# A change to a kernel

A Trainium2 kernel in raw Bass. Each change is traced through the code before it is run; then its result is given, and at the end why.

## The inputs

From the reference program:

~~~python
kernel_name = 'mk_prb_d1_jaxref_r4_b561d4'
_drawn_inputs = setup_inputs
def setup_inputs(seed: int=0):
    np.random.seed(seed)
    _w = jnp.asarray
    def _L0_attn_setup():
        import jax, jax.numpy as jnp
        import numpy as np
        D_MODEL = 512
        NUM_HEADS = 16
        DK = D_MODEL // NUM_HEADS
        key = jax.random.key(seed)
        kx, kq, kk, kv, ko = jax.random.split(key, 5)
        s = 1.0 / np.sqrt(D_MODEL)
        return {'x': jax.random.normal(kx, (4, 512, D_MODEL), dtype=jnp.float32), 'Wq': jax.random.normal(kq, (D_MODEL, D_MODEL), dtype=jnp.float32) * s, 'Wk': jax.random.normal(kk, (D_MODEL, D_MODEL), dtype=jnp.float32) * s, 'Wv': jax.random.normal(kv, (D_MODEL, D_MODEL), dtype=jnp.float32) * s, 'Wo': jax.random.normal(ko, (D_MODEL, D_MODEL), dtype=jnp.float32) * s}
    _L0_attn_in = _L0_attn_setup()
    def _L0_ffn_setup():
        import jax, jax.numpy as jnp
        import numpy as np
        B, S, H, I = (1, 64, 512, 1536)
        def _quantized_matmul(x, w, scale):
            wq = w.astype(jnp.float8_e4m3fn).astype(x.dtype)
            y = jnp.einsum('bsi,io->bso', x, wq)
            return y * scale
        key = jax.random.key(seed)
        ks = jax.random.split(key, 7)
        return {'x': jax.random.normal(ks[0], (B, S, H), dtype=jnp.float32), 'gate_w': jax.random.normal(ks[1], (H, I), dtype=jnp.float32) * 0.02, 'up_w': jax.random.normal(ks[2], (H, I), dtype=jnp.float32) * 0.02, 'down_w': jax.random.normal(ks[3], (I, H), dtype=jnp.float32) * 0.02, 'gate_scale': jax.random.uniform(ks[4], (I,), dtype=jnp.float32, minval=0.5, maxval=1.5), 'up_scale': jax.random.uniform(ks[5], (I,), dtype=jnp.float32, minval=0.5, maxval=1.5), 'down_scale': jax.random.uniform(ks[6], (H,), dtype=jnp.float32, minval=0.5, maxval=1.5)}
    _L0_ffn_in = _L0_ffn_setup()
    _d = {'L0_attn_x': _L0_attn_in['x'], 'L0_attn_Wq': _L0_attn_in['Wq'], 'L0_attn_Wk': _L0_attn_in['Wk'], 'L0_attn_Wv': _L0_attn_in['Wv'], 'L0_attn_Wo': _L0_attn_in['Wo'], 'L0_ffn_gate_w': _L0_ffn_in['gate_w'], 'L0_ffn_up_w': _L0_ffn_in['up_w'], 'L0_ffn_down_w': _L0_ffn_in['down_w'], 'L0_ffn_gate_scale': _L0_ffn_in['gate_scale'], 'L0_ffn_up_scale': _L0_ffn_in['up_scale'], 'L0_ffn_down_scale': _L0_ffn_in['down_scale']}
    _x0 = _d['L0_attn_x']
    _d['L0_attn_x'] = jax.random.normal(jax.random.fold_in(jax.random.key(seed), 1), (4, 1024, 512), dtype=_x0.dtype)
    del _x0
    return _d
def setup_inputs(seed=0):
    import zlib
    import numpy as np
    out = dict(_drawn_inputs(seed))
    spreads = {}
    factors = {}
    for name, (base, spread) in spreads.items():
        noise = np.random.default_rng([zlib.crc32(name.encode()), seed]).standard_normal(out[name].shape)
        drawn = base * np.exp(spread * noise) if base else spread * noise
        out[name] = jnp.asarray(drawn.astype(out[name].dtype))
    for name, factor in factors.items():
        out[name] = (out[name] * factor).astype(out[name].dtype)
    return out
~~~

## The kernel

This version passes the check below. Parts that the changes do not touch are left out, as marked.

~~~python
from contextlib import ExitStack
import concourse.bass as bass
from concourse import mybir
F32 = mybir.dt.float32
F16 = mybir.dt.float16
BF16 = mybir.dt.bfloat16
I32 = mybir.dt.int32
U32 = mybir.dt.uint32
ALU = mybir.AluOpType
ACT = mybir.ActivationFunctionType
AX = mybir.AxisListType
ds = bass.ds
P = 128
B, S, D = 4, 1024, 512
H, DK = 16, 32
INNER = 1536
KC = D // P
FC = INNER // P
NH = B * H
# ... lines 20 to 22 left out
QB = S // P
VE = 2 * DK + 2
VN = 2 * DK + 1
HI, LO = 0, 1
TERMS = ((HI, HI), (HI, LO), (LO, HI))
# ... lines 28 to 34 left out
HEADS_PER_IT = 4
NIT = NH // HEADS_PER_IT
LAG = S // (2 * P)
FT = 2 * P
# ... lines 39 to 55 left out
ROWS = (6, 7)
# ... lines 57 to 59 left out
NM, NE = len(M_UNITS), len(E_UNITS)
UNIT_WIDTH = [sum(w for _, _, w in pieces) for pieces in E_UNITS]
# ... lines 62 to 74 left out
POOL_LOW = (1, 2, 4)
DVE_LOW = tuple(u for u in range(NE) if u not in POOL_LOW)
RING = 5
# ... lines 78 to 90 left out
PV_STEP = {1: (0, 1), 2: (2,), 3: (3,), 5: (7,), 6: (6,), 7: (5,), 8: (4,)}
FIRST_ROW, LAST_ROW = (0, 7), (3, 4)
ROW_STEP = {6: 0, 15: 1, 24: 2, 32: 3}
DOWN_STEP = {0: [(0, 0), (0, 1)], 1: [(0, 2)], 2: [(0, 3)], 3: [(0, 4)], 4: [(0, 5)],
             9: [(1, 0), (1, 1)], 10: [(1, 2)], 11: [(1, 3)], 12: [(1, 4)], 13: [(1, 5)]}
DOWN_PIECES = 6
ADD_DOWN_STEP = {5: 0, 14: 1}
GATE_STEP = {4: 0, 6: 1, 8: 2, 14: 3, 16: 4, 18: 5, 22: 6, 23: 7, 25: 8, 27: 9, 31: 10, 33: 11}
UP_STEP = {5: 0, 7: 1, 13: 2, 15: 3, 17: 4, 18: 5, 22: 6, 24: 7, 26: 8, 27: 9, 31: 10, 34: 11}
TANH_STEP = {k + 1: f for k, f in UP_STEP.items()}
SWIGLU_STEP = {k + 2: f for k, f in UP_STEP.items()}
FUSE_STEP = {**{k + 3: f // 2 for k, f in UP_STEP.items() if f > 1 and f % 2 == 1}, 15: 0}
# ... lines 103 to 108 stand in the diff
    if k + STEPS in table and it > 0:
        found.append((table[k + STEPS], it - 1))
    return found
def of_head(table, n, u):
    found = [(table[u], n)] if u in table else []
    if u + U in table and n > 0:
        found.append((table[u + U], n - 1))
    return found
def wait(eng, sem, value):
    if value > 0:
        eng.wait_ge(sem, value)
class Rows:
    pass
def load_head(sp, rows, n, i):
    for dst, dram, parts in ((rows.q_st[i], rows.q_dram, (HI, LO, HI)), (rows.k_st[i], rows.k_dram, (HI, HI, LO))):
        for r, w in enumerate(parts):
            sp.dma_start(dst[r * DK:(r + 1) * DK, :], dram[w, ds(n, 1)].rearrange("a d t -> (a d) t")
# ... lines 126 to 132 left out
def maxima_scores(nc, pe, rows, banks, m, i, units):
    part = slice(0, 3 * DK)
    for u in units:
        blk, k0, w = M_UNITS[u]
        wait(pe, rows.m_red, NM * m + u + 1 - len(banks))
        nc.tensor.matmul(banks[u % len(banks)][:, 0:w], rows.q_st[i][part, blk * P:(blk + 1) * P],
                         rows.k_st[i][part, k0:k0 + w], start=True, stop=True).then_inc(rows.m_mm, 1)
def row_maxima(nc, dve, rows, banks, m, par, units):
    mx = rows.mx[par]
    for u in units:
# ... lines 143 to 148 left out
        src = banks[u % len(banks)][:, 0:w]
        at = mx[:, i:i + 1]
        if k0 + w == (i + 1) * P:
# ... lines 152 to 154 left out
            ins = nc.vector.tensor_tensor_reduce(
                out=rows.junk[u % 2][:, 0:w], in0=src, in1=rows.mask[:, 512 - w:512], scale=1.0,
                scalar=at if k0 else MASKED, op0=ALU.add, op1=ALU.max, accum_out=at)
        else:
            dve.wait_ge(rows.m_mm, NM * m + u + 1)
            ins = nc.vector.tensor_reduce(at, src, AX.X, ALU.max)
# ... lines 161 to 172 left out
def turn_maxima(nc, pe, rows, misc, ident, m):
    pe.wait_ge(rows.m_lo, m + 1)
    nc.tensor.transpose(misc[0:2 * MB, 0:P // 2].bitcast(F16), rows.m_part[:, :], ident[:, :]).then_inc(rows.mt_mm, 1)
def copy_row(nc, dve, rows, misc, m, i, last_use):
    dve.wait_ge(rows.mt_mm, m + 1)
    wait(dve, rows.row_loaded[(i + 2) % 4], 16 * last_use)
    nc.vector.tensor_copy(rows.m_row[i % 2][:, :], misc[0:2 * MB, 0:P // 2].bitcast(F16)).then_inc(rows.mt_copied, 1)
def prepare(nc, x, weights, ffn, scales, xn_dram, keep, rows, bank):
    wo_t, wg8, wu8, wd8, ident, s_exp, s_neg, c_out, half_gs, c_ff, ds_row = (
        keep[n] for n in ("wo_t", "wg8", "wu8", "wd8", "ident", "s_exp", "s_neg", "c_out", "half_gs", "c_ff", "ds_row"))
# ... lines 183 to 186 left out
    DCOL = D // NT
# ... lines 188 to 190 left out
    with ExitStack() as ctx:
        def sb(name, shape, dt):
            return ctx.enter_context(nc.sbuf_tensor(name, shape, dt))
        def sem(name):
            return ctx.enter_context(nc.semaphore(name))
        w_raw = [keep["shared"][:, :].rearrange("p (k d) -> p k d", k=KC)]
        w_raw += [sb(f"w_raw{m}", [P, KC, D], F32) for m in (1, 2)]
        w_part = [sb(f"w_part{i}", [P, 2, KC, D], F16) for i in range(2)]
        w_t = [sb(f"w_t{m}", [P, 2, KC, D], F16) for m in range(3)] + [wo_t]
        w_max = sb("w_max", [P, 4], F32)
        room = keep["res"][:, :, :].rearrange("p a d -> p (a d)")
        v_st = room[:, 0:H * NB * VE // 2].bitcast(F16).rearrange("p (h k e) -> p h k e", h=H, k=NB)
# ... lines 203 to 208 left out
        x_in = sb("x_in", [P, NB, D], F32)
        xn = sb("xn", [P, NB, D], F32)
        x_part = sb("x_part", [P, 2, KC, NB, P], F16)
        x_t = [sb(f"x_t{i}", [P, 2, KC, TILE], F16) for i in range(2)]
# ... lines 213 to 218 left out
        qk_st = [sb(f"qk_st{i}", [P, 2, TILE], F16) for i in range(8)]
# ... lines 220 to 274 left out
        early_banks = (bank[0], bank[1], bank[6], bank[7])
        @block.sync
        def _(sp):
# ... lines 278 to 292 left out
            def tile(t, par):
# ... lines 294 to 303 left out
                for c in range(8):
                    if (t, c) in HEADS_LOADED:
                        n = HEADS_LOADED[t, c]
                        for i in (0, KC):
# ... lines 308 to 314 left out
                    if (t, c) == (NT - 1, 5):
# ... lines 316 to 318 left out
                        sp.dma_start(keep["shared"][:, 0:KC * FT].bitcast(F16).rearrange("p (k t) -> p k t", t=FT),
                                     xn_dram[0:1].rearrange("a p w k t -> p (a w k) t")).then_inc(keep["xt_loaded"], 16)
                    dst = (q_dram if c < 4 else k_dram).rearrange(
                        "w (b c a) d (u t) -> b u c (a d) w t", b=B, c=KC, u=2)
                    sp.wait_ge(lo_done, 12 * t + c + 1)
                    sp.dma_start(dst[ds(t // 2, 1), ds(t % 2, 1), c % 4].rearrange("b u p w t -> p (b u w) t"),
# ... lines 325 to 340 left out
        def _(pool):
            nc.gpsimd.memset(ones[:, :], 1.0).then_inc(ones_ready, 1)
            nc.gpsimd.memset(ident[:, :], 0.0).then_inc(ident_zero, 1)
            pool.wait_ge(ident_zero, 1)
            nc.gpsimd.affine_select(out=ident[:, :], in_=ident[:, :], compare_op=ALU.not_equal, fill=1.0, base=0,
# ... lines 346 to 367 left out
            def x_low(t):
                pool.wait_ge(xhi_done, t + 1)
                pool.wait_ge(xt_mm, 4)
                wait(pool, x_turned[LO], 16 * (t - 1))
                for i in range(NB):
                    last = nc.gpsimd.tensor_tensor(x_part[:, LO, :, i, :], xn[:, i, :].rearrange("p (k f) -> p k f", f=P),
                                                   x_part[:, HI, :, i, :], ALU.subtract)
# ... lines 375 to 380 left out
        def wmax_bank(m):
            return bank[(2, 0, 5, 0)[m]][:, 0:P]
        def pair_of_pieces(n):
            return bank[(0, 1, 6, 7)[n]][:, :].bitcast(F16).rearrange("p (k o) -> p k o", k=2)
        @block.scalar
        def _(act):
            def x_high(t):
                act.wait_ge(xn_done, t + 1)
                wait(act, xt_mm, 4 * min(t, 1))
                wait(act, x_turned[HI], 16 * (t - 1))
                wait(act, xlo_done, t)
                nc.scalar.copy(x_part[:, HI, :, :, :].rearrange("p k i f -> p i k f"),
                               xn[:, :, :].rearrange("p i (k f) -> p i k f", f=P)).then_inc(xhi_done, 1)
            def copy_weights(m):
                for n in (0, 2):
                    act.wait_ge(wt_mm, 4 * m + n + 1)
                    nc.scalar.copy(w_t[m][:, n // 2, 0:2, :], pair_of_pieces(n)).then_inc(wt_act, 1)
            def weights_high(m):
                act.wait_ge(winv_done, m + 1)
                wait(act, wt_mm, 4 * (m - 1))
                nc.scalar.activation(w_part[m % 2][:, HI, :, :], w_raw[m % 3][:, :, :], ACT.Copy,
                                     scale=w_inv[:, m:m + 1]).then_inc(w_hi_done, 1)
            def copy_first_x():
                for n in (0, 2):
                    act.wait_ge(xt_mm, n + 1)
                    nc.scalar.copy(x_t[0][:, n // 2, 0:2, :], pair_of_pieces(n)).then_inc(xt_act, 1)
# ... lines 407 to 415 left out
            def load_scales():
# ... lines 417 to 420 left out
                act.dma_start(ds_row[:, :], down_s.rearrange("(a d) -> a d", a=1).broadcast_to([P, D])).then_inc(
# ... lines 422 to 433 left out
            def tile(t, par):
                for c in range(12):
# ... lines 436 to 440 left out
                    if c < 8:
                        wait(act, qk_stored[c], 16 * t)
                        nc.scalar.copy(qk_st[c][:, HI, :], bank[2 + c % 4][:, :]).then_inc(hi_done, 1)
                    else:
                        wait(act, v_stored, 16 * t)
                        nc.scalar.copy(v_st[:, :, c - 8, DK:2 * DK],
                                       bank[2 + c % 4][:, :].rearrange("p (h d) -> p h d", d=DK)).then_inc(hi_done, 1)
# ... lines 448 to 459 left out
        def _(dve):
# ... lines 461 to 488 left out
            def weights_max(m):
# ... lines 490 to 502 left out
                nc.vector.tensor_scalar(spread[:, m, :], ident[:, :], w_pow[:, at], None,
# ... lines 504 to 511 left out
            def weights_low(m):
                dve.wait_ge(w_hi_done, m + 1)
                nc.vector.scalar_tensor_tensor(w_part[m % 2][:, LO, :, :].rearrange("p c k -> p (c k)"),
                                               w_raw[m % 3][:, :, :].rearrange("p c k -> p (c k)"), w_inv[:, m:m + 1],
                                               w_part[m % 2][:, HI, :, :].rearrange("p c k -> p (c k)"),
# ... lines 517 to 523 left out
            def first_x_low():
                dve.wait_ge(xhi_done, 1)
                nc.vector.tensor_tensor(x_part[:, LO, :, :, :].rearrange("p k i f -> p i k f"),
                                        xn[:, :, :].rearrange("p i (k f) -> p i k f", f=P),
                                        x_part[:, HI, :, :, :].rearrange("p k i f -> p i k f"),
# ... lines 529 to 543 left out
            def magnitude(p):
                i, t = FF_PARTS[p]
                part = raw_part(i)
                dve.wait_ge(ffw_loaded[i], 16 * (t + 1))
                if i < 2:
                    nc.vector.tensor_reduce(ff_max[:, i, ds(t, 1)], part, AX.X, ALU.max,
                                            apply_absolute_value=True)
                wait(dve, rounded, p)
                nc.vector.tensor_scalar(cmag[:, :].bitcast(U32), part.bitcast(U32), EXP_BITS, None,
# ... lines 553 to 561 left out
            def take_step_off(p):
                i, t = FF_PARTS[p]
                dve.wait_ge(round_link, 3 * p + 3)
                mag, part = cmag[:, :], raw_part(i)
                if i < 2:
                    dst = (wg8, wu8)[i][:, :, :].rearrange("p k (h f) -> p (k h) f", h=2)[:, t, :]
                else:
                    dst = wd8[:, :, t * DCOL:(t + 1) * DCOL]
                    mag, part = mag.rearrange("p (c o) -> p c o", c=FC), part.rearrange("p (c o) -> p c o", c=FC)
                nc.vector.scalar_tensor_tensor(dst, mag, -1.5 * 2.0 ** -99, part, ALU.mult, ALU.add
                                               ).then_inc(rounded, 1)
            def feed_forward_maxima():
# ... lines 574 to 581 left out
                for i in range(4):
                    last = nc.vector.tensor_scalar(spread[:, i, :], ident[:, :], ff4g[:, i:i + 1], None, ALU.mult)
                last.then_inc(ffspread, 1)
            def feed_forward_factors():
                dve.wait_ge(ffmax_mm, 1)
                step(nc.vector.tensor_reduce(ff4g[:, :], bank[0][:, :].rearrange("p (n q) -> p n q", q=P), AX.X,
                                             ALU.max), 7)
                step(nc.vector.tensor_scalar(bound[:, 0:2], ff4g[:, 0:2], 2.0 ** -9, 1.125 * D, ALU.add, ALU.mult), 8)
# ... lines 590 to 623 left out
            def tile(t, par):
                plan = plan_of(t)
                for c in range(12):
# ... lines 627 to 632 left out
                    src = bank[2 + c % 4][:, :]
                    if c < 8:
                        nc.vector.tensor_tensor(qk_st[c][:, LO, :], src, qk_st[c][:, HI, :],
                                                ALU.subtract).then_inc(lo_done, 1)
                    else:
                        at = v_st[:, :, c - 8, :]
                        nc.vector.tensor_tensor(at[:, :, 0:DK], src.rearrange("p (h d) -> p h d", d=DK),
# ... lines 640 to 664 left out
                    if t >= NT - 2:
# ... lines 666 to 669 left out
                        if head == 1 and c == 1:
                            copy_row(nc, dve, rows, bank[7], 0, 0, 0)
            over_tiles(tile)
        @block.tensor
        def _(pe):
            def fill(n, block, signal):
                dst = pair_of_pieces(n)
                for k in range(2):
                    for i in range(4):
                        kc = 2 * (n % 2) + k
                        mm = nc.tensor.transpose(dst[:, k, i * P:(i + 1) * P],
                                                 block(n // 2, i, kc), ident[:, :])
                mm.then_inc(signal, 1)
            def turn_weights(m):
                for n in range(4):
# ... lines 685 to 689 left out
                    fill(n, lambda w, i, kc: w_part[m % 2][:, w, i, kc * P:(kc + 1) * P], wt_mm)
            def turn_first_x():
                for n in range(4):
                    pe.wait_ge(xhi_done if n < 2 else xlo_done, 1)
                    pe.wait_ge(wt_act if n % 2 == 0 else wt_dve, 1 + n // 2)
                    fill(n, lambda w, i, kc: x_part[:, w, kc, i, :], xt_mm)
# ... lines 696 to 698 left out
            def spread_ff_maxima():
                pe.wait_ge(rows.m_red, NM + (NM - 1) // len(early_banks) * len(early_banks) + 1)
                pe.wait_ge(ffspread, 1)
                nc.tensor.matmul(bank[0][:, :], ones[:, :], spread[:, :, :].rearrange("p n q -> p (n q)"), start=True,
# ... lines 703 to 708 left out
            def tile(t, par):
                for c in range(12):
# ... lines 711 to 724 left out
                    for wp, xp in TERMS:
                        for kc in range(KC):
                            if c < 8:
                                o = c % 4
                                lhs, rhs = w_t[c // 4][:, wp, kc, o * P:(o + 1) * P], x_t[par][:, xp, kc, :]
                            else:
                                i = c - 8
                                lhs, rhs = x_t[par][:, xp, kc, i * P:(i + 1) * P], w_t[2][:, wp, kc, :]
                            mm = nc.tensor.matmul(bank[2 + c % 4][:, :], lhs, rhs, start=first,
                                                  stop=((wp, xp) == TERMS[-1] and kc == KC - 1))
                            first = False
                    mm.then_inc(proj_mm, 1)
# ... lines 737 to 740 left out
                    if t >= NT - 2:
# ... lines 742 to 746 left out
                        if head == 1 and c == 0:
                            turn_maxima(nc, pe, rows, bank[7], ident, 0)
# ... lines 749 to 752 left out
def attend(nc, x, out, xn_dram, keep, rows, pair, bank):
    wo_t, wg8, wu8, wd8, ident, s_exp, s_neg, c_out, half_gs, c_ff, ds_row = (
        keep[n] for n in ("wo_t", "wg8", "wu8", "wd8", "ident", "s_exp", "s_neg", "c_out", "half_gs", "c_ff", "ds_row"))
    x_v = x.rearrange("b (i p) d -> (b i) p d", p=P)
    out_v = out.rearrange("b (i p) d -> (b i) p d", p=P)
    with ExitStack() as ctx:
        def sb(name, shape, dt):
            return ctx.enter_context(nc.sbuf_tensor(name, shape, dt))
        def sem(name):
            return ctx.enter_context(nc.semaphore(name))
        rows.q_st.append(sb("q_st3", [3 * DK + 2, S], F16))
        rows.k_st.append(sb("k_st3", [3 * DK + 2, S], F16))
        for i in (2, 3):
            rows.v_sb.append(sb(f"v_sb{i}", [P, QB, VE], F16))
        q_st, k_st, v_sb = rows.q_st, rows.k_st, rows.v_sb
        p32 = [sb(f"p32_{i}", [P, 512], F32) for i in range(RING)]
        probs = [sb(f"probs{i}", [P, 2, sum(UNIT_WIDTH)], F16) for i in range(2)]
        row32 = [sb(f"row32_{i}", [P, (ROWS[i] + 1) * P], F32) for i in range(2)]
        row16 = [sb(f"row16_{i}", [P, 2 * (ROWS[i] + 1) * P], F16) for i in range(2)]
        p_t = sb("p_t", [P, PT_SIZE], F16)
# ... lines 773 to 778 left out
        attn = sb("attn", [P, 2, QB, D], F32)
        a_part = sb("a_part", [P, 2, D], F16)
        a_t = sb("a_t", [P, 2, KC, P], F16)
        xt = keep["shared"][:, 0:KC * FT].bitcast(F16).rearrange("p (w k t) -> p w k t", w=2, k=KC)
# ... lines 783 to 785 left out
        fuse = sb("fuse", [P, 2, FC, FT], F16)
        ff_out = sb("ff_out", [P, D], F32)
        res = keep["res"]
        o_sb = [keep["shared"][:, KC * FT + i * D:KC * FT + (i + 1) * D] for i in range(2)]
        st_bank, m_bank = bank[0:2], bank[2:4]
        o_bank, ff_bank, misc = bank[4], bank[5:7], bank[7]
# ... lines 792 to 802 left out
        p_lo_dve = sem("p_lo_dve")
        p_lo_pool = sem("p_lo_pool")
# ... lines 805 to 808 left out
        row_exp = sem("row_exp")
# ... lines 810 to 812 left out
        row_turned = [sem(f"row_turned{i}") for i in range(2)]
        pv_mm = sem("pv_mm")
        o_link = sem("o_link")
        o_done = sem("o_done")
        ff_mm = sem("ff_mm")
        tanh_done = sem("tanh_done")
        ga_done = sem("ga_done")
        fu_done = sem("fu_done")
        fuse_hi = sem("fuse_hi")
        fuse_lo = sem("fuse_lo")
        down_mm = sem("down_mm")
        dn_link = sem("dn_link")
# ... lines 825 to 831 stand in the diff
        o_ready = sem("o_ready")
        block = ctx.enter_context(nc.Block())
        def fuse_pair(part, p):
            return fuse[:, part, 2 * p:2 * p + 2, :].rearrange("p f t -> p (f t)")
        def over_iterations(step):
            for it in range(NIT):
                step(it, it >= LAG)
        def take_low(eng, ops, units, u, n, signal):
            if u not in units:
                return
            e, at = NE * n + u, slice(u * 512, u * 512 + UNIT_WIDTH[u])
            eng.wait_ge(p_hi, e + 1)
            ops.tensor_tensor(probs[n % 2][:, LO, at], p32[e % RING][:, 0:UNIT_WIDTH[u]], probs[n % 2][:, HI, at],
# ... lines 845 to 856 stand in the diff
        def _(sp):
            def load_tile(t):
                sp.dma_start(xt[:, :, :, :].rearrange("p w k t -> p (w k) t"),
                             xn_dram[ds(t, 1)].rearrange("a p w k t -> p (a w k) t")).then_inc(xt_loaded, 16)
            for i in range(2):
                sp.sem_inc(out_stored[i], 16)
            def turn_row(n, r):
                sp.wait_ge(row_lo, 2 * n + r + 1)
                wait(sp, row_used, 2 * n - r)
                w = 2 * row_width(r)
                sp.dma_start_transpose(p_t[:, PT_AT[r]:PT_AT[r] + w].rearrange("p (b t) -> p b t", t=P),
                                       row16[r][:, :]).then_inc(row_turned[r], 16)
            def iteration(it, with_out):
                for s in range(HEADS_PER_IT):
                    n = 4 * it + s
                    if n + 3 < NH:
                        wait(sp, e_mm, NE * n)
                        load_head(sp, rows, n + 3, (s + 3) % 4)
                    if n + 2 < NH:
                        wait(sp, pv_mm, 2 * (n - 1))
                        load_v(sp, rows, n + 2, (s + 2) % 4)
                    if with_out and s in (1, 2):
                        turn_attention(s - 1, it - LAG)
                    if with_out and s in (2, 3):
                        store_out(2 * (it - LAG) + s - 2, s - 2, it - LAG)
# ... lines 882 to 885 left out
                    if n + 1 < NH:
                        store_row(sp, rows, (s + 1) % 4, n + 2)
                    for r in range(2):
                        turn_row(n, r)
                    if s == 3 and it < NIT - 1:
                        sp.wait_ge(ff_mm, FC * (it + 1))
                        load_tile(it + 1)
            def turn_attention(i, r):
                sp.wait_ge(split_done, 2 * r + i + 1)
                wait(sp, op_mm, 2 * r + i)
                sp.dma_start_transpose(a_t[:, :, :, :].rearrange("p w k t -> p (w k) t"),
                                       a_part[:, :, :].rearrange("p w d -> p (w d)")).then_inc(turned, 16)
            def store_out(b, i, r):
# ... lines 899 to 907 stand in the diff
            for i in range(4):
                sp.wait_ge(q_loaded[i], 96 * NIT)
                sp.wait_ge(v_loaded[i], 16 * NIT)
                sp.wait_ge(row_loaded[i], 16 * NIT)
            sp.wait_ge(xt_loaded, 16 * NIT)
            sp.wait_ge(turned, 16 * 2 * (NIT - LAG))
        @block.gpsimd
        def _(pool):
            pool.sem_inc(res_done, 1)
            nc.gpsimd.memset(k_st[3][3 * DK:3 * DK + 2, :], MSCALE).then_inc(ones_set, 1)
            pool.wait_ge(ones_set, 1)
            nc.gpsimd.tensor_copy(mask_bf[:, :], rows.mask[:, 512 - P:512]).then_inc(bf_set, 1)
            nc.gpsimd.tensor_copy(ident_bf[:, :], ident[:, :]).then_inc(bf_set, 1)
            def add_down(i, t):
                at = res[:, ds(t % 4 * 2 + i, 1), :].rearrange("p a d -> p (a d)")
                pool.wait_ge(dn_link, 2 * t + i + 1)
                pool.wait_ge(xb_loaded, 16 * (t + 1))
                nc.gpsimd.tensor_tensor(at, ff_out[:, :], at, ALU.add).then_inc(res_done, 1)
            def low_of_attention(i, r, part, rows):
                pool.wait_ge(split_link, 2 * r + i + 1)
                nc.gpsimd.tensor_tensor(part[:, LO, :], rows, part[:, HI, :], ALU.subtract).then_inc(split_done, 1)
            def low_of_fuse(p, t):
                pool.wait_ge(fuse_hi, FP * t + p + 1)
                nc.gpsimd.tensor_tensor(fuse_pair(LO, p), fu[p % FU][:, :], fuse_pair(HI, p),
                                        ALU.subtract).then_inc(fuse_lo, 1)
            def select(u, n):
# ... lines 934 to 938 left out
                at = p32[(NE * n + u) % RING][:, :].rearrange("p (b q) -> p b q", q=P)
# ... lines 940 to 947 left out
            def iteration(it, with_out):
                for s in range(HEADS_PER_IT):
                    n = 4 * it + s
                    for u in range(U):
# ... lines 952 to 954 left out
                        for unit, head in of_head(LOW_STEP, n, u):
                            take_low(pool, nc.gpsimd, POOL_LOW, unit, head, p_lo_pool)
                        if u in ROW_LOW_STEP:
                            low_of_row(ROW_LOW_STEP[u], n)
                        if u == 2 and n + 1 < NH:
                            low_maxima(nc, pool, rows, n + 1, (s + 1) % 2)
                        for p, ti in at_step(FUSE_STEP, it, k):
                            low_of_fuse(p, ti)
                        if k in ADD_DOWN_STEP and it > 0:
                            add_down(ADD_DOWN_STEP[k], it - 1)
                        if with_out and k - 1 in SPLIT_STEP:
                            i, r = SPLIT_STEP[k - 1], it - LAG
                            low_of_attention(i, r, a_part, attention_rows(i, r))
            over_iterations(iteration)
            take_low(pool, nc.gpsimd, POOL_LOW, 4, NH - 1, p_lo_pool)
# ... lines 970 to 980 stand in the diff
                e, w = NE * n + u, UNIT_WIDTH[u]
                act.wait_ge(exp_done, e + 1)
                if u in DIAGONAL:
                    act.wait_ge(diag_done, ND * n + sorted(DIAGONAL).index(u) + 1)
                if u == 0:
                    wait(act, pv_mm, 2 * (n - 1))
                nc.scalar.copy(probs[n % 2][:, HI, u * 512:u * 512 + w], p32[e % RING][:, 0:w]).then_inc(p_hi, 1)
            def exponentials(u, n):
                e, w = NE * n + u, UNIT_WIDTH[u]
                act.wait_ge(e_mm, e + 1)
                old = e - RING
                wait(act, p_lo_pool, low_parts(POOL_LOW, old))
                wait(act, p_lo_dve, low_parts(DVE_LOW, old))
                nc.scalar.activation(p32[e % RING][:, 0:w], st_bank[u % 2][:, 0:w],
                                     ACT.Exp, scale=s_exp[:, :]).then_inc(exp_done, 1)
            def exponentials_of_row(r, n):
                act.wait_ge(row_bias_set, 2 * n + r + 1)
                wait(act, row_lo, 2 * (n - 1) + r + 1)
                nc.scalar.activation(row32[r][:, :], row_bank[r][:, 0:row_width(r)], ACT.Exp,
                                     bias=row_bias[:, r:r + 1], scale=s_exp[:, :]).then_inc(row_exp, 1)
            def high_of_row(r, n):
                act.wait_ge(row_exp, 2 * n + r + 1)
                wait(act, row_turned[r], 16 * n)
                nc.scalar.copy(row16[r][:, 0:row_width(r)], row32[r][:, :]).then_inc(row_hi, 1)
# ... lines 1005 to 1010 left out
            def high_of_fuse(p, t):
# ... lines 1012 to 1014 left out
                nc.scalar.copy(fuse_pair(HI, p), fu[p % FU][:, :]).then_inc(fuse_hi, 1)
            def iteration(it, with_out):
                for s in range(HEADS_PER_IT):
                    n = HEADS_PER_IT * it + s
                    for u in range(U):
# ... lines 1020 to 1028 left out
                        if u == 1 and n + 1 < NH:
                            high_maxima(nc, act, rows, n + 1, (s + 1) % 2)
                        for f, t in at_step(TANH_STEP, it, k):
                            tanh_of_gate(f, t)
                        for p, t in at_step(FUSE_STEP, it, k):
                            high_of_fuse(p, t)
                        if with_out and k in SPLIT_STEP:
                            i, r = SPLIT_STEP[k], it - LAG
                            act.wait_ge(o_done, 2 * HEADS_PER_IT * it)
                            wait(act, turned, 16 * (2 * r + i))
                            nc.scalar.copy(a_part[:, HI, :], attention_rows(i, r)).then_inc(split_link, 1)
            over_iterations(iteration)
            take_high(NE - 1, NH - 1)
            for k in range(STEPS, STEPS + 3):
                for f, t in at_step(TANH_STEP, NIT - 1, k):
# ... lines 1044 to 1054 stand in the diff
                batch, head = n // H, n % H
                dve.wait_ge(pv_mm, 2 * n + half + 1)
                nc.vector.reciprocal(rsum[:, :], o_half[:, :, 2 * DK])
                nc.vector.tensor_reduce(o_sum[:, :, :], o_half[:, :, 0:2 * DK].rearrange("p i (w d) -> p i d w", w=2),
                                        AX.X, ALU.add).then_inc(o_link, 1)
                dve.wait_ge(o_link, 2 * n + half + 1)
                blocks = slice(half * QB // 2, (half + 1) * QB // 2)
                dst = attn[:, ds(batch % 2, 1), blocks, ds(head * DK, DK)].rearrange("p a i d -> p (a i) d")
# ... lines 1063 to 1073 stand in the diff
                blk = (r % 4) * 2 + i
                nc.vector.scalar_tensor_tensor(
                    o_sb[i][:, :], src[:, :], c_out[:, 0:1],
                    res[:, ds(blk, 1), :].rearrange("p a d -> p (a d)"), ALU.mult, ALU.add).then_inc(o_ready, 1)
            def scale_down(i, t):
                dve.wait_ge(down_mm, 2 * t + i + 1)
                dve.wait_ge(res_done, 2 * t + i + 1)
                nc.vector.tensor_tensor(ff_out[:, :], misc[:, :], ds_row[:, :], ALU.mult).then_inc(dn_link, 1)
            def swiglu(f, t):
                g = FC * t + f
                dve.wait_ge(tanh_done, g + 1)
                wait(dve, fu_done, g)
# ... lines 1086 to 1100 left out
            def iteration(it, with_out):
                for s in range(HEADS_PER_IT):
                    n = 4 * it + s
                    for u in range(U):
# ... lines 1105 to 1111 left out
                        if n + 2 < NH:
                            row_maxima(nc, dve, rows, m_bank, n + 2, s % 2, M_STEP.get(u, ()))
                        for unit, head in of_head(LOW_STEP, n, u):
                            take_low(dve, nc.vector, DVE_LOW, unit, head, p_lo_dve)
                        if k in ROW_STEP and n + 1 < NH:
                            copy_row(nc, dve, rows, misc, n + 1, (s + 1) % 4, it if s == 0 else it + 1)
                        if u == U - 1 and n > 0:
                            normalise(n - 1, 1)
                        if with_out and k in ADD_OUT_STEP:
                            add_output(ADD_OUT_STEP[k], it - LAG)
                        if k in ADD_DOWN_STEP and it > 0:
                            scale_down(ADD_DOWN_STEP[k], it - 1)
            over_iterations(iteration)
            take_low(dve, nc.vector, DVE_LOW, NE - 1, NH - 1, p_lo_dve)
            for k in range(STEPS, STEPS + 3):
                for f, t in at_step(SWIGLU_STEP, NIT - 1, k):
                    swiglu(f, t)
            for half in range(2):
# ... lines 1130 to 1145 stand in the diff
                e = NE * n + u
                wait(pe, exp_done, e - 1)
                if u == 3:
                    pe.wait_ge(row_exp, 2 * n + 2)
                at = 0
                for j, q0, w in E_UNITS[u]:
                    mm = nc.tensor.matmul(st_bank[u % 2][:, at:at + w], k_st[s][:, j * P:(j + 1) * P],
                                          q_st[s][:, q0:q0 + w], start=True, stop=True)
                    at += w
                mm.then_inc(e_mm, 1)
            def scores_of_row(n, s, r):
                if r == 0:
                    pe.wait_ge(rows.m_red, NM * min(n + 2, NH))
                else:
                    pe.wait_ge(exp_done, NE * n + 3)
                part, i, w = slice(0, 3 * DK), ROWS[r], row_width(r)
                for at, size in ((0, 512), (512, w - 512)):
                    nc.tensor.matmul(row_bank[r][:, at:at + size], q_st[s][part, i * P:(i + 1) * P],
                                     k_st[s][part, at:at + size], start=True, stop=at == 0)
# ... lines 1165 to 1168 left out
            def probabilities(n, i, j, part):
                if i in ROWS:
                    at = PT_AT[ROWS.index(i)] + part * (i + 1) * P + j * P
                    return p_t[:, at:at + P]
                at = p_column(j, i)
                return probs[n % 2][:, part, at:at + P]
            def values(n, s, i):
                if i in FIRST_ROW:
                    wait(pe, o_done, 2 * n + i // (QB // 2))
                if i in ROWS:
                    pe.wait_ge(row_turned[ROWS.index(i)], 16 * (n + 1))
                for j in range(i + 1):
                    for part in (HI, LO):
                        mm = nc.tensor.matmul(o_half[:, i % (QB // 2), :], probabilities(n, i, j, part),
                                              v_sb[s][:, j, 0:VN], start=(j == 0 and part == HI),
                                              stop=(j == i and part == LO))
                if i in ROWS:
                    mm.then_inc(row_used, 1)
                if i in LAST_ROW:
                    mm.then_inc(pv_mm, 1)
            def start_values(n, s, uses, units):
                if units < NE:
                    pe.wait_ge(v_loaded[s], 16 * uses)
                pe.wait_ge(p_lo_dve, len(DVE_LOW) * n + low_parts(DVE_LOW, units - 1))
                pe.wait_ge(p_lo_pool, len(POOL_LOW) * n + low_parts(POOL_LOW, units - 1))
            def feed_forward(h, f, it):
# ... lines 1195 to 1198 left out
                for part in (HI, LO):
                    for kc in range(KC):
                        mm = nc.tensor.matmul(ff_bank[f % 2][:, h * FT:(h + 1) * FT],
                                              (wg8, wu8)[h][:, kc, f * P:(f + 1) * P], xt[:, part, kc, :],
                                              start=(part == HI and kc == 0), stop=(part == LO and kc == KC - 1))
                if h == 1:
                    mm.then_inc(ff_mm, 1)
            def down(i, piece, t):
                units = range(piece * FC // DOWN_PIECES, (piece + 1) * FC // DOWN_PIECES)
                if i == 0:
                    pe.wait_ge(fuse_lo, FP * t + units[-1] // 2 + 1)
                for f in units:
                    for part in (HI, LO):
                        mm = nc.tensor.matmul(misc[:, :], fuse[:, part, f, i * P:(i + 1) * P], wd8[:, f, :],
# ... lines 1213 to 1226 stand in the diff
                    mm = nc.tensor.matmul(out[:, :], src[:, ap, kc, :], wo_t[:, wp, kc, :],
                                          start=(m == 0), stop=(m == len(products) - 1))
                if piece == PROJ_PIECES - 1:
                    mm.then_inc(op_mm, 1)
            def iteration(it, with_out):
                first = it == 0
                r = it - LAG
                for s in range(HEADS_PER_IT):
                    n = 4 * it + s
                    for u in range(U):
                        k = s * U + u
                        if u == 0:
# ... lines 1239 to 1245 left out
                        if n + 2 < NH:
                            units = M_STEP.get(u, ())
                            if 0 in units:
                                pe.wait_ge(q_loaded[(s + 2) % 4], 96 * ((it + 1) if s < 2 else (it + 2)))
                                pe.wait_ge(row_exp, 2 * n + 1)
# ... lines 1251 to 1256 left out
                        if k in ROW_STEP and n + 1 < NH:
# ... lines 1258 to 1263 left out
                            turn_maxima(nc, pe, rows, misc, ident, n + 1)
                        if not first:
                            for i, piece in DOWN_STEP.get(k, ()):
                                if piece == 0:
                                    pe.wait_ge(mt_copied, 4 * it + 1 + i)
                                down(i, piece, it - 1)
                        if k in GATE_STEP:
                            feed_forward(0, GATE_STEP[k], it)
                        if k in UP_STEP:
                            feed_forward(1, UP_STEP[k], it)
                        if with_out:
                            for i, piece in PROJ_STEP.get(k, ()):
                                if piece == 0:
                                    pe.wait_ge(mt_copied, 4 * it + 3 + i)
                                    pe.wait_ge(turned, 16 * (2 * r + i + 1))
# ... lines 1279 to 1314 stand in the diff
    v_dram = nc.dram_tensor("v_parts", (NH, P, QB, VE), F16, kind="Internal").ap()
    xn_dram = nc.dram_tensor("xn_parts", (NIT, P, 2, KC, FT), F16, kind="Internal").ap()
    with ExitStack() as ctx:
        def sb(name, shape, dt):
            return ctx.enter_context(nc.sbuf_tensor(name, shape, dt))
        def sem(name):
            return ctx.enter_context(nc.semaphore(name))
        pair = [ctx.enter_context(nc.psum_tensor(f"pair{i}", [P, 2 * 512], F32)) for i in range(2)]
        bank = [pair[i // 2][:, i % 2 * 512:(i % 2 + 1) * 512] for i in range(4)]
        bank += [ctx.enter_context(nc.psum_tensor(f"bank{i}", [P, 512], F32)) for i in range(4, 8)]
        keep = {"wo_t": sb("wo_t", [P, 2, KC, D], F16), "wg8": sb("wg8", [P, KC, INNER], F16),
                "wu8": sb("wu8", [P, KC, INNER], F16), "wd8": sb("wd8", [P, FC, D], F16),
                "ident": sb("ident", [P, P], F16), "s_exp": sb("s_exp", [P, 1], F32),
                "s_neg": sb("s_neg", [P, 1], F32),
                "c_out": sb("c_out", [P, 1], F32), "half_gs": sb("half_gs", [P, FC], F32),
                "c_ff": sb("c_ff", [P, FC], F32), "ds_row": sb("ds_row", [P, D], F32),
                "res": sb("res", [P, QB, D], F32), "v_stored": sem("v_stored"),
                "shared": sb("shared", [P, KC * D], F32), "xt_loaded": sem("xt_loaded")}
        rows = Rows()
        rows.q_dram, rows.k_dram, rows.v_dram = q_dram, k_dram, v_dram
        rows.q_st = [sb(f"q_st{i}", [3 * DK + 2, S], F16) for i in range(3)]
        rows.k_st = [sb(f"k_st{i}", [3 * DK + 2, S], F16) for i in range(3)]
        rows.v_sb = [sb(f"v_sb{i}", [P, QB, VE], F16) for i in range(2)]
# ... lines 1338 to 1341 left out
        rows.m_part = sb("m_part", [P, 2 * MB], F16)
        rows.m_row = [sb(f"m_row{i}", [2 * MB, P], F16) for i in range(2)]
# ... lines 1344 to 1353 left out
        prepare(nc, x, (wq, wk, wv, wo), (gate_w, up_w, down_w), (gate_s, up_s, down_s), xn_dram, keep, rows, bank)
        attend(nc, x, out, xn_dram, keep, rows, pair, bank)
_INS = ["L0_attn_x", "L0_attn_Wq", "L0_attn_Wk", "L0_attn_Wv", "L0_attn_Wo", "L0_ffn_gate_w", "L0_ffn_up_w",
        "L0_ffn_down_w", "L0_ffn_gate_scale", "L0_ffn_up_scale", "L0_ffn_down_scale"]
def kernel(**inputs):
# ... lines 1359 to 1368 left out
    args.append(nc.dram_tensor("out_0", (B, S, D), F32, kind="ExternalOutput").ap())
# ... lines 1370 to 1372 left out
~~~

## The check

Each version is built for the chip and then run in the instruction-level simulator with its race detector on. The run must end, and the outputs must be finite and agree with the reference within bounds. A version can fail by a data race, a semaphore race, a deadlock, NaN or inf, wrong values, a read of memory that it has not written, or a refusal by the build. The simulator fills memory that was never written with NaN and refuses most reads of bytes that still belong to an earlier tile. The race detector takes semaphore waits and drains, with what follows from them, as order. Queue order serves between TensorE's matmuls and transposes, except in the row-tile case below; on another engine it does not order a compute instruction's write after an earlier compute instruction's read, whatever the distance. It also counts as data races, when nothing orders them, two engines on one PSUM bank and 32-partition quadrant, reads included; two matmuls from different row tiles of one tiling mode into one bank and quadrant; and two Pool instructions in which different Q7 cores both read or both write the same 16 partitions, the cores being counted from each operand's start partition. A wait on an engine's compute instruction covers its earlier compute instructions. Most reads of SBUF or PSUM bytes last written under another tensor's name are refused, padding included.

## Change 1, to the kernel above

~~~diff
--- before.py
+++ after.py
@@ -103,6 +103,7 @@
 SPLIT_STEP = {12: 0, 20: 1}
 PROJ_STEP = {19: [(0, 0)], 20: [(0, 1)], 21: [(0, 2)], 28: [(1, 0)], 29: [(1, 1)], 30: [(1, 2)]}
 PROJ_PIECES = 3
+NLATE = 4
 ADD_OUT_STEP = {22: 0, 31: 1}
 def at_step(table, it, k):
     found = [(table[k], it)] if k in table else []
@@ -825,7 +826,6 @@
         res_done = sem("res_done")
         split_link = sem("split_link")
         split_done = sem("split_done")
-        turn_mm = sem("turn_mm")
         turned = sem("turned")
         late_turned = sem("late_turned")
         op_mm = sem("op_mm")
@@ -845,12 +845,11 @@
                               ALU.subtract).then_inc(signal, 1)
         def row_width(r):
             return (ROWS[r] + 1) * P
-        late_part = [probs[0][:, HI, i * 2 * D:(i + 1) * 2 * D].rearrange("p (w d) -> p w d", w=2)
-                     for i in range(2)]
-        late_t = [probs[0][:, LO, i * 2 * D:(i + 1) * 2 * D].rearrange("p (w k t) -> p w k t", w=2, k=KC)
-                  for i in range(2)]
-        def late(i, r):
-            return 2 * (r - (NIT - LAG)) + i
+        last_probs = probs[0][:, :, :].rearrange("p w e -> p (w e)")
+        late_part = [last_probs[:, b * 2 * D:(b + 1) * 2 * D].rearrange("p (w d) -> p w d", w=2) for b in range(NLATE)]
+        late_t = [p32[b][:, :].bitcast(F16).rearrange("p (w k t) -> p w k t", w=2, k=KC) for b in range(NLATE)]
+        def of_late(b):
+            return b % 2, NIT - LAG + b // 2
         def attention_rows(i, r):
             return attn[:, ds((r // 4) % 2, 1), ds((r % 4) * 2 + i, 1), :].rearrange("p a i d -> p (a i d)")
         @block.sync
@@ -899,9 +898,23 @@
                 sp.wait_ge(o_ready, 2 * r + i + 1)
                 sp.dma_start(out_v[ds(b, 1)].rearrange("a p d -> p (a d)"), o_sb[i][:, :]).then_inc(out_stored[i], 16)
             over_iterations(iteration)
-            for r in range(NIT - LAG, NIT):
-                for i in range(2):
-                    store_out(2 * r + i, i, r)
+            def turn_late(b):
+                i, r = of_late(b)
+                sp.wait_ge(split_done, 2 * r + i + 1)
+                if b >= NLATE:
+                    sp.wait_ge(op_mm, 2 * (NIT - LAG) + b - NLATE + 1)
+                sp.dma_start_transpose(late_t[b % NLATE].rearrange("p w k t -> p (w k) t"),
+                                       late_part[b % NLATE].rearrange("p w d -> p (w d)")).then_inc(late_turned, 16)
+            sp.wait_ge(p_lo_pool, len(POOL_LOW) * NH)
+            sp.wait_ge(p_lo_dve, len(DVE_LOW) * NH)
+            for b in range(NLATE):
+                turn_late(b)
+            for b in range(2 * LAG):
+                if b + NLATE < 2 * LAG:
+                    turn_late(b + NLATE)
+                i, r = of_late(b)
+                store_out(2 * r + i, i, r)
+            sp.wait_ge(late_turned, 16 * 2 * LAG)
             for i in range(2):
                 sp.wait_ge(out_stored[i], 16 * (NIT + 1))
                 sp.wait_ge(row_turned[i], 16 * NH)
@@ -970,11 +983,11 @@
             for k in range(STEPS, STEPS + 3):
                 for p, t in at_step(FUSE_STEP, NIT - 1, k):
                     low_of_fuse(p, t)
-            for i in range(2):
-                add_down(i, NIT - 1)
-            for r in range(NIT - LAG, NIT):
-                for i in range(2):
-                    low_of_attention(i, r, late_part[i], attention_rows(i, r))
+            for b in range(2 * LAG):
+                i, r = of_late(b)
+                low_of_attention(i, r, late_part[b % NLATE], attention_rows(i, r))
+                if b in (3, 5):
+                    add_down((b - 3) // 2, NIT - 1)
         @block.scalar
         def _(act):
             def take_high(u, n):
@@ -1044,11 +1057,13 @@
                     tanh_of_gate(f, t)
                 for p, t in at_step(FUSE_STEP, NIT - 1, k):
                     high_of_fuse(p, t)
-            act.wait_ge(o_done, 2 * NH)
-            for r in range(NIT - LAG, NIT):
-                for i in range(2):
-                    wait(act, turn_mm, late(i, r) - 1)
-                    nc.scalar.copy(late_part[i][:, HI, :], attention_rows(i, r)).then_inc(split_link, 1)
+            for b in range(2 * LAG):
+                i, r = of_late(b)
+                if b in (0, LAG):
+                    act.wait_ge(o_done, 2 * NH - 1 + b // LAG)
+                if b >= NLATE:
+                    act.wait_ge(late_turned, 16 * (b - NLATE + 1))
+                nc.scalar.copy(late_part[b % NLATE][:, HI, :], attention_rows(i, r)).then_inc(split_link, 1)
         @block.vector
         def _(dve):
             def normalise(n, half):
@@ -1063,11 +1078,6 @@
                 nc.vector.tensor_tensor(dst, o_sum[:, :, :],
                                         rsum[:, :].unsqueeze(2).broadcast_to([P, QB // 2, DK]),
                                         ALU.mult).then_inc(o_done, 1)
-            def copy_turned(i, r):
-                dve.wait_ge(turn_mm, late(i, r) + 1)
-                dve.wait_ge(op_mm, 2 * r + i - 1)
-                nc.vector.tensor_copy(late_t[i].rearrange("p w k t -> p (w k t)"),
-                                      bank[i][:, :].bitcast(F16)).then_inc(late_turned, 1)
             def add_output(i, r, src=misc):
                 dve.wait_ge(op_mm, 2 * r + i + 1)
                 dve.wait_ge(out_stored[i], 16 * (r + 1))
@@ -1130,16 +1140,12 @@
                 normalise(NH - 1, half)
             for i in range(2):
                 scale_down(i, NIT - 1)
-            def last_iteration(r, more):
-                copy_turned(1, r)
-                add_output(0, r, bank[2])
-                if more:
-                    copy_turned(0, r + 1)
-                add_output(1, r, bank[3])
-            copy_turned(0, NIT - LAG)
-            dve.wait_ge(res_done, 2 * NIT + 1)
-            for r in range(NIT - LAG, NIT):
-                last_iteration(r, r < NIT - 1)
+            dve.wait_ge(res_done, 2 * (NIT - 1) + 1)
+            for b in range(2 * LAG):
+                i, r = of_late(b)
+                if b == 2 * LAG - 2:
+                    dve.wait_ge(res_done, 2 * NIT + 1)
+                add_output(i, r, bank[2 + i])
         @block.tensor
         def _(pe):
             def scores(n, s, u):
@@ -1213,14 +1219,6 @@
                                               start=(f == 0 and part == HI), stop=(f == FC - 1 and part == LO))
                 if piece == DOWN_PIECES - 1:
                     mm.then_inc(down_mm, 1)
-            def turn_attention(i, r, out, src):
-                pe.wait_ge(split_done, 2 * r + i + 1)
-                dst = out[:, :].bitcast(F16).rearrange("p (w k t) -> p w k t", w=2, k=KC)
-                for part in (HI, LO):
-                    for kc in range(KC):
-                        mm = nc.tensor.transpose(dst[:, part, kc, :], src[:, part, kc * P:(kc + 1) * P],
-                                                 ident[:, :])
-                mm.then_inc(turn_mm, 1)
             def project(i, piece, r, out=misc, src=a_t):
                 products = [(ap, wp, kc) for ap, wp in TERMS for kc in range(KC)]
                 for m, (ap, wp, kc) in list(enumerate(products))[piece * 4:piece * 4 + 4]:
@@ -1279,36 +1277,25 @@
                                 project(i, piece, r)
             over_iterations(iteration)
             start_values(NH - 1, 3, NIT, 3)
-            for i in range(3):
+            for i in range(4):
                 values(NH - 1, 3, i)
             pe.wait_ge(o_ready, 2 * (NIT - LAG))
             for piece in range(DOWN_PIECES - 1):
                 down(0, piece, NIT - 1)
             start_values(NH - 1, 3, NIT, NE)
-            for i in (3, 7, 6, 5, 4):
+            for i in (7, 6, 5, 4):
                 values(NH - 1, 3, i)
             down(0, DOWN_PIECES - 1, NIT - 1)
             pe.wait_ge(dn_link, 2 * NIT - 1)
             for piece in range(DOWN_PIECES):
                 down(1, piece, NIT - 1)
-            def last_turn(i, r):
-                wait(pe, late_turned, late(i, r) - 1)
-                turn_attention(i, r, bank[i], late_part[i])
-            def last_project(i, r):
+            pe.wait_ge(row_exp, 2 * NH)
+            for b in range(2 * LAG):
+                i, r = of_late(b)
                 pe.wait_ge(o_ready, 2 * r + i - 1)
-                pe.wait_ge(late_turned, late(i, r) + 1)
+                pe.wait_ge(late_turned, 16 * (b + 1))
                 for piece in range(PROJ_PIECES):
-                    project(i, piece, r, bank[2 + i], late_t[i])
-            def last_iteration(r, more):
-                last_turn(1, r)
-                last_project(0, r)
-                if more:
-                    last_turn(0, r + 1)
-                last_project(1, r)
-            pe.wait_ge(row_exp, 2 * NH)
-            last_turn(0, NIT - LAG)
-            for r in range(NIT - LAG, NIT):
-                last_iteration(r, r < NIT - 1)
+                    project(i, piece, r, bank[2 + i], late_t[b % NLATE])
 def build(nc, x, wq, wk, wv, wo, gate_w, up_w, down_w, gate_s, up_s, down_s, out):
     q_dram = nc.dram_tensor("q_parts", (2, NH, DK, S), F16, kind="Internal").ap()
     k_dram = nc.dram_tensor("k_parts", (2, NH, DK, S), F16, kind="Internal").ap()
~~~

### Trace

1. The diff, hunk by hunk.
- `NLATE = 4` is added.
- Semaphore `turn_mm` is removed.
- `late_part` becomes four slices of 1024 F16 in flattened `probs[0]`; `late_t` becomes `p32[0..3]` bitcast to F16; `of_late(b)` gives `(b % 2, 12 + b // 2)`.
- Sync tail: new `turn_late`, a DMA transpose `late_part` to `late_t`, incrementing `late_turned` by 16; waits on `split_done`, `op_mm`, `p_lo_pool`, `p_lo_dve`.
- Pool tail: `low_of_attention` for b = 0..7, `add_down` after b = 3 and 5.
- ScalarE tail: waits on `o_done` and `late_turned`, copies into `late_part[b % 4]`.
- VectorE: `copy_turned` removed; `add_output` from `bank[2 + i]`, `res_done` waits split.
- TensorE: `turn_attention` removed; `values` row 3 moved before `down`; tail projects from `late_t[b % 4]`.

2. Constants. NH = 64, NIT = 16, LAG = 1024 // 256 = 4, so b runs 0..7 and r runs 12..15. The main loop has 12 iterations with output, which leaves `split_done`, `split_link`, `op_mm` and `o_ready` at 24 each.

3. Shapes and space. `p32[b]` is [128, 512] F32, so 1024 F16 = 2 × 4 × 128, matching `late_t`. `late_part` needs 4096 F16 of `probs[0]`. The old code held 2048 in HI and 2048 in LO, so the flat view has at least 4096. No tensor is added. The transpose is F16, SBUF to SBUF, issued from SP, the same stream as the other transposes, so no second transposing stream appears. `late_t` is written by the DMA under the name `p32_b` before the projection reads it under that name.

4. Are earlier users of `p32[0..3]` finished before the DMA writes them? SP waits `p_lo_pool >= len(POOL_LOW) * NH` and `p_lo_dve >= len(DVE_LOW) * NH`, the full counts. Each `take_low` follows `p_hi`, which follows `exp_done` and `diag_done`. All reads and writes of `p32` precede those increments, so this closes.

5. May ScalarE write `late_part` at b = 0 after only `o_done >= 127`? `probs[0]` belongs to even heads, last head 62. `o_done` 127 is `normalise(63, 0)`, behind `pv_mm >= 127`, a matmul of head 63 that follows all of head 62's matmuls on TensorE. Head 62's low parts precede those matmuls through `start_values`. Rows read at b = 0..3 are blocks (r % 4) × 2 + i = 0..3, half 0, complete at 127. At b = 4 the wait is 128, for blocks 4..7. Both are covered.

6. `add_output` and `res`. Block b of `res` for r = 12..15 comes from tiles t = 12..15. `res_done` starts at 1; tiles up to 14 bring it to 31, the first wait. Tile 15 writes blocks 6 and 7, read at b = 6, 7 after `res_done >= 33`. `scale_down(1, 15)` waits `res_done >= 32`, given by `add_down(0, 15)` after b = 3 on Pool, which needs ScalarE b = 0..3, `dn_link >= 31` and `xb_loaded >= 256`. ScalarE b ≤ 3 needs `o_done >= 127`, earlier on VectorE. Pool b = 4, 5 need ScalarE b = 4, 5, which need `o_done >= 128` and `late_turned`, both available without `add_output`. `add_down(1, 15)` then follows `dn_link >= 32`. No cycle there.

7. SP order for deadlock. SP issues turns 0..3, then turn 4 (`split_done >= 29`, `op_mm >= 25`), store 0, turn 5 (`op_mm >= 26`), store 1, turn 6 (`op_mm >= 27`), and so on. Projection 2 waits `o_ready >= 25`, from `add_output` 0, which waits `out_stored[0] >= 16 × 13`, met by main-loop stores. `add_output` 2 needs store 0, issued after turn 4. `add_output` 3 needs store 1. Turn 7 needs projection 3, which needs `o_ready >= 26`. Every wait points backwards; the chain ends.

8. Reuse of `late_t` and banks. Turn b ≥ 4 waits `op_mm >= 24 + b − 4 + 1`, the projection that read slot b % 4. Projection b into `bank[2 + i]` waits `o_ready >= 2r + i − 1`, the `add_output` of b − 2 on the same bank. Closed, given that the `late_turned` waits mean what they claim, which is the next question.

9. Does `late_turned >= 16 × (b + 1)` mean that transpose b has landed? One semaphore counts all eight DMAs: `.then_inc(late_turned, 16)`. The loop `for b in range(NLATE): turn_late(b)` issues turns 0, 1, 2, 3 with waits `split_done >= 25, 26, 27, 28` only. Nothing in those waits follows from `late_turned`: ScalarE waits on it only `if b >= NLATE`, Pool's `low_of_attention` waits only `split_link`, and the `op_mm` wait on SP is also only for b ≥ 4. So turn 1 may be issued while turn 0 is in flight, and likewise turns 2 and 3. The Trainium skill, "DMA: Bandwidth & Descriptors", states that a DMA's 16 comes from engines that finish independently, that completion is not FIFO per issuing engine, and that with two DMAs in flight on one semaphore a later DMA's increments can fill the count for an earlier one. TensorE's `pe.wait_ge(late_turned, 16)` at b = 0 can thus be met by parts of turns 0 to 3, while `late_t[0]` is incomplete. ScalarE's `act.wait_ge(late_turned, 16)` at b = 4 has the same ambiguity before it overwrites `late_part[0]`. At a middle trip, b = 2, the value 48 can be made of turns 0, 1 and 3. At b = 7 the value 128 is the full count and is unambiguous.

10. Contrast with `turned` in the main loop, which also uses one semaphore. There `wait(sp, op_mm, 2 * r + i)` holds each transpose until the previous projection, which waited for the previous transpose's 16, so one DMA is in flight at a time. The old `late_turned` was incremented by 1 from VectorE instructions in order. The new code has neither property for turns 0..3.

11. Moved `values` row 3. It now runs after `start_values(NH - 1, 3, NIT, 3)`, which covers units 0..2 only. In the main loop `PV_STEP` places row 3 one step after row 2, so row 3 might need a further unit. `E_UNITS` and `p_column` are in lines left out, so this is not decided. `pv_mm` order stays row 3 then row 4, giving 127 then 128.

12. Weighing. The printed lines show up to four transposes sharing `late_turned` with no order among them and waits at partial counts 16, 32, 48. This fault is structural and holds on every schedule. The unordered read of `late_t[0]` by TensorE follows from it and would be a data race only as a consequence of that wait. The row 3 question stays open and would be met earlier as a data race if real, but nothing printed shows it. The forecast is a semaphore race on `late_turned`, first at the wait for 16.

Verdict before the run: it fails with a semaphore race (chance of passing: 10 in 100).

### Result

The version failed with a semaphore race.

~~~text
SemaphoreRace: Activation (I-10901) waits for semaphore $209 late_turned >= 16, which can be met by SP (I-4596) (incremented it to 16) and also by SP (I-4600) (incremented it to 48): on hardware the wait may pass after either.
~~~

## Trying a fix

Step 9 found this fault. Activation's wait is `act.wait_ge(late_turned, 16 * (b - NLATE + 1))` at b = 4; both named SP increments, to 16 and to 48, come from `turn_late`. Each slot needs its own semaphore, which keeps the four transposes in flight.

~~~diff
--- before.py
+++ after.py
@@ -828,5 +828,5 @@
         split_done = sem("split_done")
         turned = sem("turned")
-        late_turned = sem("late_turned")
+        late_turned = [sem(f"late_turned{b}") for b in range(NLATE)]
         op_mm = sem("op_mm")
         o_ready = sem("o_ready")
@@ -905,5 +905,6 @@
                     sp.wait_ge(op_mm, 2 * (NIT - LAG) + b - NLATE + 1)
                 sp.dma_start_transpose(late_t[b % NLATE].rearrange("p w k t -> p (w k) t"),
-                                       late_part[b % NLATE].rearrange("p w d -> p (w d)")).then_inc(late_turned, 16)
+                                       late_part[b % NLATE].rearrange("p w d -> p (w d)")).then_inc(
+                                           late_turned[b % NLATE], 16)
             sp.wait_ge(p_lo_pool, len(POOL_LOW) * NH)
             sp.wait_ge(p_lo_dve, len(DVE_LOW) * NH)
@@ -915,5 +916,6 @@
                 i, r = of_late(b)
                 store_out(2 * r + i, i, r)
-            sp.wait_ge(late_turned, 16 * 2 * LAG)
+            for b in range(2 * LAG - NLATE, 2 * LAG):
+                sp.wait_ge(late_turned[b % NLATE], 16 * (b // NLATE + 1))
             for i in range(2):
                 sp.wait_ge(out_stored[i], 16 * (NIT + 1))
@@ -1063,5 +1065,5 @@
                     act.wait_ge(o_done, 2 * NH - 1 + b // LAG)
                 if b >= NLATE:
-                    act.wait_ge(late_turned, 16 * (b - NLATE + 1))
+                    act.wait_ge(late_turned[b % NLATE], 16 * (b // NLATE))
                 nc.scalar.copy(late_part[b % NLATE][:, HI, :], attention_rows(i, r)).then_inc(split_link, 1)
         @block.vector
@@ -1294,5 +1296,5 @@
                 i, r = of_late(b)
                 pe.wait_ge(o_ready, 2 * r + i - 1)
-                pe.wait_ge(late_turned, 16 * (b + 1))
+                pe.wait_ge(late_turned[b % NLATE], 16 * (b // NLATE + 1))
                 for piece in range(PROJ_PIECES):
                     project(i, piece, r, bank[2 + i], late_t[b % NLATE])
~~~

Each semaphore counts two transposes, b and b + 4. The second waits on `op_mm` from projection b, which waited for the first's 16, so a wait for 16 has one source and 32 is the full count. The cost is three more semaphores, two more than before change 1, likely within the 256 on the core, of which some are reserved. The main remaining risk is row 3 after `start_values(NH - 1, 3, NIT, 3)`, whose units stand in left-out lines. Chance of passing: 85 in 100.

The patched version passed the check.

The pass confirms that one semaphore per slot removes the race, and that row 3 in its moved place, which the forecast tied to left-out lines, draws no complaint. The patched version was not run on a chip. The patch cures the fault: all four transposes can still be in flight, and no part of the change is given up beyond two semaphores more than before it. The ScalarE, TensorE and SP waits were tested only together.

## Why change 1 failed

The deciding rule is in the Trainium skill, "DMA: Bandwidth & Descriptors": the engines of a DMA finish independently, so a partial total over several DMAs in flight does not say which one has landed. Before the change, ScalarE waited on `turn_mm`, raised by 1 by TensorE's transposes, and TensorE waited on `late_turned`, raised by 1 by VectorE's copies. Each count was raised by one engine in order.

A chip can be harmed too (not run): ScalarE may overwrite a source still being read, and TensorE may read an unfinished `late_t`.

The trace in hindsight. Steps 9 and 10 decided it: turns 0 to 3 have no order among them on one semaphore, and ScalarE's wait at b = 4, which the message reports, is among the waits that step 9 lists.

Step 9 also blamed TensorE's `pe.wait_ge(late_turned, 16 * (b + 1))`. The message does not name it; the patched version replaces it with a per-slot wait, and no run tested that line alone.

Step 11 rested on left-out lines (`E_UNITS`, `p_column`) and stayed open. The patched version keeps row 3 in its moved place and passes, so the checker finds no race there. The same pass supports the orderings of steps 4 to 8 in the simulator.

To carry over. When a change issues several DMAs back to back onto one semaphore and waits for partial counts such as 16 × (b + 1), check for each wait that every increment it does not count is ordered after that wait, or after the increments that it counts. Where an increment comes after neither, give each slot in flight its own semaphore, wait for the full count of all the DMAs in flight, or add the missing order.
